# A change to a kernel

A Trainium2 kernel in raw Bass. Each change is traced through the code before it is run; then its result is given, and at the end why.

## The inputs

From the reference program:

~~~python
kernel_name = 'mk_perceiver_d1_seqx_r4_3e5853'
~~~

The reference program's inputs, by name, type and shape:

~~~text
x: float32 [16, 64, 256]
ctx_1024: float32 [16, 256, 256]
mask_BxS2_bk0: bool [16, 256]
L0_xattn_Wq: float32 [256, 256]
L0_xattn_Wkv: float32 [256, 512]
L0_xattn_Wproj: float32 [256, 256]
L0_xattn_bproj: float32 [256]
L0_attn_norm_w: float32 [256]
L0_attn_norm_b: float32 [256]
L0_attn_in_proj_w: float32 [1024, 256]
L0_attn_conv_w: float32 [512, 1, 4]
L0_attn_conv_b: float32 [512]
L0_attn_x_proj_w: float32 [33, 512]
L0_attn_dt_w: float32 [512, 1]
L0_attn_dt_b: float32 [512]
L0_attn_A_log: float32 [512, 16]
L0_attn_D_skip: float32 [512]
L0_attn_out_proj_w: float32 [256, 512]
L0_ffn_w_gate: float32 [1024, 256]
L0_ffn_w_up: float32 [1024, 256]
L0_ffn_w_down: float32 [256, 1024]
~~~

## The kernel

This version passes the check below. Parts that the changes do not touch are left out, as marked.

~~~python
from contextlib import ExitStack
import concourse.bass as bass
from concourse import mybir
ALU = mybir.AluOpType
ACT = mybir.ActivationFunctionType
AX = mybir.AxisListType.X
F32 = mybir.dt.float32
BF16 = mybir.dt.bfloat16
U8 = mybir.dt.uint8
P = 128
B, L, D = 16, 64, 256
LK = 256
H, HD = 16, 16
KD = D // P
NT = B * L // P
TK = 2 * LK
UNITS = 8
DI, DS, DC = 512, 16, 4
NC = DI // P
TG = 512
NG = B * L // TG
SG = TG // L
FI = 1024
NFI = FI // P
EPS = 1e-5
HUGE = 3.4028234663852886e38
QSCALE = HD ** -0.5
# ... lines 28 to 44 stand in the diff
LAG_INVERT, LAG_COPY_ODD, LAG_COPY_EVEN = 1, 3, 3
PE_KEYS0, PE_KEYS1, PE_QUERIES_IN, PE_QUERIES, PE_VALS0 = 0, 1, 2, 3, 4
# ... lines 47 to 49 left out
EARLY_BANKS = (5, 6, 7, 5, 6, 7, 0, 1)
# ... lines 51 to 56 left out
class Tile:
# ... lines 58 to 60 left out
        self.half = i + c // 2
# ... lines 62 to 65 left out
    def last(self):
        return self.t == NT - 1
def build(nc, x, ctx_t, mask, wq, wkv, wproj, bproj, vecs, cons, win, wall, wout, wg, wu, wd, out):
    with ExitStack() as ctx:
        def sb(name, shape, dt=F32):
            return ctx.enter_context(nc.sbuf_tensor(name, shape, dt))
        from_one = {e: [] for e in (PE, ACTE, DVE, POOL, SP)}
        def sem(name, by=None):
            s = ctx.enter_context(nc.semaphore(name))
            if by is not None:
                from_one[by].append(s)
            return s
        con = sb("con", [P, NCON])
        vec = sb("vec", [P, NVEC])
        ident = con[:, CON_ID:CON_ID + P]
# ... lines 81 to 94 left out
        xn3 = sb("xn3", [P, D])
        win_sb = sb("win_sb", [P, KD, 2 * DI])
        wall_sb = sb("wall_sb", [P, NC, P])
        wout_sb = sb("wout_sb", [P, NC, D])
        diagd = sb("diagd", [P, NC, P])
# ... lines 100 to 106 stand in the diff
        bsb = yz[:, 1]
        o_even = yz[:, 0, 0:D].rearrange("p (g q) -> p g q", g=4)
        att = yz[:, 0, D:2 * D].rearrange("p (g q) -> p g q", g=4)
        dtb = sb("dtb", [P, TG])
        bounce = nc.dram_tensor("bounce", (NG, NROWS, TG), F32).ap()
        bt = sb("bt", [P, GT, NH, HN])
# ... lines 113 to 119 left out
        both = sb("both", [P, 27648])
# ... lines 121 to 134 left out
        xn1t = first_use(25344, 256).rearrange("p (k t) -> p k t", k=KD)
        wproj_sb = first_use(25600, 512).rearrange("p (k n) -> p k n", k=KD)
# ... lines 137 to 145 stand in the diff
        f_hqb = [dtb[:, P * k:P * (k + 1)].bitcast(BF16) for k in range(2)]
        f_hqtb = [dtb[:, P * (2 + k):P * (3 + k)].bitcast(BF16).rearrange("p (k t) -> p k t", k=KD)
                  for k in range(2)]
        f_s = [sb(f"f_s{t}", [P, 16]) for t in range(NT)]
# ... lines 150 to 157 stand in the diff
        C_M2, C_CL2, C_INV2, C_A, C_OUT = range(5)
        wq3 = [w[:].rearrange("p k n -> p (k n)") for w in (wgq, wuq, wdq)]
# ... lines 160 to 163 left out
        ps = ctx.enter_context(nc.psum_tensor("ps", [P, 8 * 512], F32))
        def bank(k, n=1):
            return ps[:, 512 * k:512 * (k + n)]
        def pairs_of_scores(tile, u):
            return tile.last() or tile.t == NT - 2 and u >= 5
        def pt_bank(tile, u):
            return bank(2 + u % 2 if pairs_of_scores(tile, u) else 5 + 2 * (u % 2))
        def score_bank(tile, u):
            return bank(u % 2 if tile.last() else u % 4)
# ... lines 173 to 181 stand in the diff
        o_view = o_ps.rearrange("p (g r q) -> p g r q", g=4, r=2)
# ... lines 183 to 204 left out
        masked = sem("masked", DVE)
# ... lines 206 to 209 left out
        pt_in_sb = [sem("pt_in_sb0", ACTE), sem("pt_in_sb1", DVE)]
        pv_done = sem("pv_done", PE)
        o_even_ready, att_ready = sem("o_even_ready", DVE), sem("att_ready", DVE)
        proj_ready, y1_ready = sem("proj_ready", PE), sem("y1_ready", DVE)
        resid_ready = sem("resid_ready", POOL)
        x3t_ready, xnt_ready = sem("x3t_ready", PE), sem("xnt_ready", ACTE)
# ... lines 216 to 219 left out
        inproj_ready, z_sb = sem("inproj_ready", PE), sem("z_sb", ACTE)
        conv_step, xc_ready = sem("conv_step", DVE), sem("xc_ready", ACTE)
        z_silu = sem("z_silu", ACTE)
        pr_ready, bsb_ready = sem("pr_ready", PE), sem("bsb_ready", ACTE)
        bounced, dt_loaded, delta_ready = sem("bounced"), sem("dt_loaded"), sem("delta_ready", ACTE)
        dt_spread = sem("dt_spread", PE)
        bt_ready, bt_sb, bd_ready = sem("bt_ready", PE), sem("bt_sb", DVE), sem("bd_ready", POOL)
        u_first, u_second = sem("u_first", DVE), sem("u_second", POOL)
        ut_ready = sem("ut_ready", PE)
        ut_dve, ut_act = sem("ut_dve", DVE), sem("ut_act", ACTE)
        c_loaded = [sem(f"c_loaded{n}") for n in range(NH * GT)]
        da_zero, da_ready, da_first = sem("da_zero", POOL), sem("da_ready", ACTE), sem("da_first", ACTE)
        db_ready, h_ready = sem("db_ready", PE), sem("h_ready", DVE)
        g_ready, y_seed, y_acc = sem("g_ready", POOL), sem("y_seed", PE), sem("y_acc", PE)
        yz_ready, yzt_ready, yz_sb = sem("yz_ready", DVE), sem("yzt_ready", PE), sem("yz_sb", ACTE)
        outproj_ready, x2_ready = sem("outproj_ready", PE), sem("x2_ready", DVE)
# ... lines 236 to 239 left out
        f_hqt, f_hqt_sb = sem("f_hqt", PE), sem("f_hqt_sb", ACTE)
        f_gate, f_up, f_silu = sem("f_gate", PE), sem("f_up", PE), sem("f_silu", ACTE)
# ... lines 242 to 244 left out
        f_gq, f_gqt, f_gqt_sb = sem("f_gq", DVE), sem("f_gqt", PE), sem("f_gqt_sb", ACTE)
        f_down, f_out = sem("f_down", PE), sem("f_out", DVE)
# ... lines 247 to 249 left out
        def count(n):
            return (max(n, 0) if isinstance(n, int) else n) + 1
# ... lines 252 to 254 left out
        def lagged(tile, u, lag, first, fn, only=None):
# ... lines 256 to 263 left out
        class Half:
            def __init__(self, hu):
                self.hu, self.g, self.idx = hu, hu // (NC * NH * GT), hu // (NH * GT)
                self.c, self.nh, self.tt = self.idx % NC, hu // GT % NH, hu % GT
                self.slot = hu // GT
# ... lines 269 to 274 stand in the diff
            return bank(3 if t % 2 and t > 2 else 2)[:, 0:D]
        def inner_parts(t):
            if t < NT - 1:
                return [slice(0, FI)]
            return [slice(0, FI // 2), slice(FI // 2, FI)]
        def f_inner(n):
            return bank(5 - n).bitcast(BF16)
        block = ctx.enter_context(nc.Block())
        @block.sync
        def _(sp):
# ... lines 285 to 309 left out
            for g in range(NG):
# ... lines 311 to 320 left out
                for nh in range(NH):
                    for tt in range(GT):
# ... lines 323 to 325 left out
                        rows = bounce[g, nh * HN:(nh + 1) * HN, tt * P:(tt + 1) * P]
# ... lines 327 to 337 left out
        def _(pe):
            start(pe, PE)
            def scores(tile, u, n):
# ... lines 341 to 346 left out
                for bb in range(2):
                    for v in range(u, u + n):
                        rows = slice(32 * (v % 4), 32 * (v % 4) + 32)
# ... lines 350 to 509 left out
            def x_proj(g, c, k, free):
                pe.wait_ge(free[0], count(free[1]))
                pe.wait_ge(xc_ready, count(g * NC + c + 1))
                mm = pe.matmul(bank(k), wall_sb[:, c], xc[:, ring_x(g, c)], start=c == 0, stop=c == NC - 1)
                if c == NC - 1:
                    mm.then_inc(pr_ready, 1)
# ... lines 516 to 519 left out
            def turn_b(g, k, free):
                pe.wait_ge(free[0], count(free[1]))
                pe.wait_ge(bsb_ready, count(g + 1))
                for tt in range(GT):
                    mm = pe.matmul(bank(k)[:, tt * DS:(tt + 1) * DS], bsb[:, tt * P:(tt + 1) * P],
                                   ident[:, B_ROW:B_ROW + DS], start=True, stop=True)
                mm.then_inc(bt_ready, 1)
            def turn_u(i, k, free):
                pe.wait_ge(free[0], count(free[1]))
                if i < NC:
                    pe.wait_ge(u_first, count(i + 1))
                else:
                    pe.wait_ge(u_second, count(i - NC + 1))
# ... lines 533 to 590 stand in the diff
                for c in range(NC):
                    mm = pe.matmul(bank(k)[:, tt % 2 * D:(tt % 2 + 1) * D], yz[:, tt % 2, c * P:(c + 1) * P],
                                   wout_sb[:, c], start=c == 0, stop=c == NC - 1)
# ... lines 594 to 611 stand in the diff
                        mm = pe.matmul(bank(6 + n), f_hqtb[t % 2][:, j], wgq[:, j, n * 512:(n + 1) * 512],
                                       start=j == 0, stop=j == KD - 1)
                mm.then_inc(f_gate, 1)
            def up(t):
                if t == 0:
                    pe.wait_ge(h_ready, count(NHU - 1))
                pe.wait_ge(f_gu_ready, count(t))
                for n in range(2):
                    for j in range(KD):
                        mm = pe.matmul(bank(n), f_hqtb[t % 2][:, j], wuq[:, j, n * 512:(n + 1) * 512],
# ... lines 622 to 632 left out
            def down(t):
# ... lines 634 to 638 left out
                for n, cols in enumerate(inner_parts(t)):
                    pe.wait_ge(f_gqt_sb, count(t + 1 + n))
                    for j in range(cols.start // P, cols.stop // P):
                        mm = pe.matmul(f_down_ps(t), f_gqtb[t % 2][:, j], wdq[:, j], start=j == 0, stop=j == NFI - 1)
                mm.then_inc(f_down, 1)
# ... lines 644 to 647 left out
            x_proj(0, 2, 5, (conv_step, NC * DC))
            turn_probs(t7, 7)
            x_proj(0, 3, 5, (conv_step, NC * DC))
            values(t7, 7)
# ... lines 652 to 726 stand in the diff
            accumulate(NHU - 2)
            turn_input(2, 4)
            up(1)
            gates(2)
# ... lines 731 to 772 left out
        def _(act):
# ... lines 774 to 846 left out
            def copy_gates(g, tt, k):
                act.wait_ge(inproj_ready, count(g * 2 * NC + NC + tt + 1))
                act.activation(zst[:, g, tt], bank(k), ACT.Copy).then_inc(z_sb, 1)
# ... lines 850 to 861 left out
            def silu_gates_of(g, tt, k):
                act.wait_ge(inproj_ready, count(g * 2 * NC + NC + tt + 1))
                act.activation(zst[:, g, tt], bank(k), ACT.Silu).then_inc(z_sb, 1)
            def silu_gates(g):
                act.wait_ge(z_sb, count(g * NC + NC))
                gates = zst[:, g].rearrange("p t d -> p (t d)")
                act.activation(gates, gates, ACT.Silu).then_inc(z_silu, 1)
            def copy_pr(g, k):
                act.wait_ge(pr_ready, count(g + 1))
                act.wait_ge(bounced, 16 * g)
                act.wait_ge(bt_ready, count(g))
                act.activation(bsb, bank(k), ACT.Copy).then_inc(bsb_ready, 1)
            def softplus(g, cs, dt, ready):
# ... lines 875 to 881 stand in the diff
                act.wait_ge(da_zero, count(1))
                act.wait_ge(delta_ready, count(1))
                tts = slice(GT // 2 * half, GT // 2 * (half + 1))
                for n in range(HN):
                    act.activation(da[0].rearrange("p (a s n t) -> p a s n t", a=GT, n=HN, s=2)[:, tts, :, n, 1:L],
                                   delta[:, 0].rearrange("p (a s t) -> p a s t", a=GT, s=2)[:, tts, :, 1:L],
                                   ACT.Exp, scale=a_neg[:, 0, n:n + 1]).then_inc(da_ready if half else da_first, 1)
            def decay(sl, n):
                idx, nh = sl // NH, sl % NH
                g, c = idx // NC, idx % NC
                if n == 0:
                    if sl < 2:
                        act.wait_ge(da_zero, count(sl + 1))
                    else:
# ... lines 896 to 909 stand in the diff
                act.wait_ge(yzt_ready, count(g * GT + tt + 1))
                if g == 0 and tt < 2:
                    act.wait_ge(bt_ready, count(NG))
                    act.wait_ge(bounced, 16 * NG)
                    act.wait_ge(proj_ready, count(NT))
                else:
                    act.wait_ge(outproj_ready, count(g * GT + tt - 1))
                act.activation(yz[:, tt % 2], bank(k), ACT.Copy).then_inc(yz_sb, 1)
            def copy_input(t, k):
                act.wait_ge(f_hqt, count(t + 1))
                act.wait_ge(f_up, count(t - 1))
                act.activation(f_hqtb[t % 2].rearrange("p k t -> p (k t)"), f_turn(k), ACT.Copy
                               ).then_inc(f_hqt_sb, 1)
# ... lines 923 to 937 left out
            slot(1)
            copy_xnt(Tile(0, NT - 2))
# ... lines 940 to 974 stand in the diff
                act.wait_ge(f_gu_ready, count(t - 1))
# ... lines 976 to 982 left out
            def copy_inner(t):
                act.wait_ge(f_down, count(t - 1))
                for n, cols in enumerate(inner_parts(t)):
                    act.wait_ge(f_gqt, count(t + 1 + n))
# ... lines 987 to 995 stand in the diff
            silu_gate(2)
            copy_yz(1, 0, 2)
            round_inner(1)
            copy_yz(1, 1, 2)
# ... lines 1000 to 1026 left out
        def _(dve):
# ... lines 1028 to 1175 left out
            def late_constants():
                dve.tensor_copy(identb[:], ident).then_inc(consts, 1)
                for c in range(NC):
                    dve.tensor_scalar(diagd[:, c], ident, vec[:, VEC_D + c:VEC_D + c + 1], None, ALU.mult
# ... lines 1180 to 1190 stand in the diff
                    w = vec[:, VEC_CONVW + c * DC + tap:VEC_CONVW + c * DC + tap + 1]
                    if back == 0:
                        dve.tensor_scalar(acc, inner, w, vec[:, VEC_CONVB + c:VEC_CONVB + c + 1], ALU.mult,
                                          ALU.add).then_inc(conv_step, 1)
                    else:
                        dve.wait_ge(conv_step, count((g * NC + c) * DC + back))
                        dve.scalar_tensor_tensor(acc[:, :, back:], inner[:, :, 0:L - back], w, acc[:, :, back:],
                                                 ALU.mult, ALU.add).then_inc(conv_step, 1)
# ... lines 1199 to 1214 left out
            def scan(hu):
                e = Half(hu)
                if hu == 0:
# ... lines 1218 to 1237 stand in the diff
                dve.wait_ge(xc_ready, count(c + 1))
                dve.wait_ge(ut_ready, count(c - 1))
                dve.tensor_tensor(u_sb[:, c % 2], delta[:, c], xc[:, c], ALU.mult).then_inc(u_first, 1)
            def copy_b(g, k):
                dve.wait_ge(bt_ready, count(g + 1))
                if g:
                    dve.wait_ge(bd_ready, count(NH * GT))
# ... lines 1245 to 1251 stand in the diff
                dve.wait_ge(resid_ready, count(NT))
# ... lines 1253 to 1259 stand in the diff
            def ffn_statistics(t):
                s = f_s[t]
                dve.wait_ge(x2_ready, count(t + 1))
                dve.bn_stats(s[:, C_ST:C_ST + 6], input_row(t)).then_inc(f_st, 1)
                dve.wait_ge(f_st, count(t * 2 + 1))
                dve.sem_inc(passed, 1)
                dve.bn_aggr(s[:, C_MV:C_MV + 2], s[:, C_ST:C_ST + 6]).then_inc(f_st, 1)
            def input_scale(t):
                s = f_s[t]
                def col(c, n=1):
                    return s[:, c:c + n]
                dve.wait_ge(f_xn, count(t + 1))
                dve.tensor_reduce(col(C_M), f_h[t % 2], AX, ALU.max, apply_absolute_value=True).then_inc(f_max, 1)
                dve.wait_ge(f_max, count(t + 1))
                dve.tensor_scalar(col(C_CL), col(C_M), EPS, 1.0 / 127.0, ALU.max, ALU.mult).then_inc(f_cl, 1)
                dve.wait_ge(f_cl, count(t + 1))
                dve.reciprocal(col(C_INV), col(C_CL)).then_inc(f_inv, 1)
                dve.tensor_scalar(col(C_SG, 2), wmean[:, 0:2], col(C_CL), None, ALU.mult).then_inc(f_sgs, 1)
# ... lines 1278 to 1305 left out
            def output(t):
# ... lines 1307 to 1309 left out
                dve.scalar_tensor_tensor(f_o[t % 2][:], f_down_ps(t), f_s2[t][:, C_OUT:C_OUT + 1], input_row(t),
                                         ALU.mult, ALU.add).then_inc(f_out, 1)
# ... lines 1312 to 1318 left out
            copy_ut(0, 6)
            norm_y1(t7)
            for hu in range(NHU):
# ... lines 1322 to 1356 stand in the diff
            inner_scale(0)
            product(1)
            largest(1)
            gate(NG * NC - 1)
# ... lines 1361 to 1407 left out
        def _(pool):
# ... lines 1409 to 1442 left out
            def pool_resid(tile):
                pool.wait_ge(ln_out[1], count(tile.t + 1))
                pool.tensor_tensor(x_of(tile), y1[:], z[:], ALU.add).then_inc(resid_ready, 1)
# ... lines 1446 to 1450 left out
            t7 = Tile(0, NT - 1)
# ... lines 1452 to 1462 stand in the diff
                pool.wait_ge(h_ready, count(hu + 1))
                pool.wait_ge(c_loaded[e.block], 16 * (e.g + 1))
                pool.wait_ge(y_acc, count(hu - RING_G + 1))
                pool.tensor_tensor(g_sb[:, hu % RING_G].rearrange("p (n s t) -> p s n t", n=HN, s=2),
                                   h_sb[:, hu % RING_H].rearrange("p (s n t) -> p s n t", n=HN, s=2),
                                   cb[:, e.nh, e.tt].rearrange("p (n s t) -> p s n t", n=HN, s=2), ALU.mult
                                   ).then_inc(g_ready, 1)
            def u_of(c):
                i = NC + c
# ... lines 1472 to 1478 stand in the diff
                pool.wait_ge(f_st, count(t * 2 + 2))
                pool.tensor_tensor(s[:, C_VE:C_VE + 1], s[:, C_MV + 1:C_MV + 2], eps[:], ALU.add).then_inc(f_ve, 1)
                pool.wait_ge(f_ve, count(t + 1))
                pool.tensor_tensor(s[:, C_RS:C_RS + 1], s[:, C_VE:C_VE + 1], neg_half[:], ALU.pow).then_inc(f_rs, 1)
                if t == 0:
                    pool.wait_ge(inproj_ready, count(NG * 2 * NC))
                pool.wait_ge(f_rs, count(t + 1))
                pool.wait_ge(f_hi_ready, count(t - 1))
                pool.tensor_scalar(f_h[t % 2], resid[:, t], s[:, C_MV:C_MV + 1], s[:, C_RS:C_RS + 1], ALU.subtract,
                                   ALU.mult).then_inc(f_xn, 1)
            def round_input(t):
                pool.wait_ge(f_inv, count(t + 1))
                pool.wait_ge(f_hq, count(t - 1))
                pool.tensor_scalar(f_hi[t % 2], f_h[t % 2], f_s[t][:, C_INV:C_INV + 1], MAGIC, ALU.mult, ALU.add
                                   ).then_inc(f_hi_ready, 1)
                if t == 0:
                    pool.wait_ge(delta_ready, count(NG * NC))
                pool.wait_ge(f_hi_ready, count(t + 1))
                pool.wait_ge(f_hqt, count(t - 1))
                pool.tensor_scalar(f_hqb[t % 2], f_hi[t % 2], MAGIC, 127.0, ALU.subtract, ALU.min).then_inc(f_hq, 1)
# ... lines 1499 to 1501 left out
            for k in range(2):
                pool.memset(da[k].rearrange("p (s t) -> p s t", t=L)[:, :, 0:1], 0.0).then_inc(da_zero, 1)
            spread_b(0, 0, 0)
            rstds(1, t7)
            for b in range(1, NH * GT):
                spread_b(0, b // GT, b % GT)
            pool.wait_ge(proj_ready, count(NT))
            for hu in range(NHU - 1):
                weigh(hu)
# ... lines 1511 to 1524 stand in the diff
            round_input(3)
            normal_input(4)
            normal_input(5)
            round_input(4)
# ... lines 1529 to 1533 left out
def kernel(**inputs):
# ... lines 1535 to 1541 left out
    def rows(v):
        return per_partition(v).reshape(P, -1)
    x_proj = a["L0_attn_x_proj_w"]
    wall = np.zeros((DI, P), np.float32)
    wall[:, :DS] = x_proj[1 + DS:].T
    wall[:, DS] = x_proj[0]
    wall[:, B_ROW:B_ROW + DS] = x_proj[1:1 + DS].T
    head = np.arange(P)
# ... lines 1550 to 1556 stand in the diff
        "ctx_t": a["ctx_1024"].reshape(NT, TK, KD, P).transpose(0, 3, 2, 1),
        "mask": np.broadcast_to(a["mask_BxS2_bk0"].reshape(1, B * LK), (P, B * LK)),
# ... lines 1559 to 1582 left out
~~~

## The check

Each version is built for the chip and then run in the instruction-level simulator with its race detector on. The run must end, and the outputs must be finite and agree with the reference within bounds. A version can fail by a data race, a semaphore race, a deadlock, NaN or inf, wrong values, a read of memory that it has not written, or a refusal by the build. The simulator fills memory that was never written with NaN and refuses most reads of bytes that still belong to an earlier tile. The race detector takes semaphore waits and drains, with what follows from them, as order. Queue order serves between TensorE's matmuls and transposes, except in the row-tile case below; on another engine it does not order a compute instruction's write after an earlier compute instruction's read, whatever the distance. It also counts as data races, when nothing orders them, two engines on one PSUM bank and 32-partition quadrant, reads included; two matmuls from different row tiles of one tiling mode into one bank and quadrant; and two Pool instructions in which different Q7 cores both read or both write the same 16 partitions, the cores being counted from each operand's start partition. A wait on an engine's compute instruction covers its earlier compute instructions. Most reads of SBUF or PSUM bytes last written under another tensor's name are refused, padding included.

## Change 1, to the kernel above

~~~diff
--- before.py
+++ after.py
@@ -28,17 +28,21 @@
 MAGIC = 12582912.0
 VEC_CONVW, VEC_CONVB, VEC_DTW, VEC_DTB, VEC_D, VEC_ALOG, VEC_NW, VEC_NB = 0, 16, 20, 24, 28, 32, 96, 98
 NVEC = 100
-CON_ID, CON_PAR, CON_M64 = 0, 128, 130
+QR = 32
+CON_ID, CON_PAR, CON_BAND = 0, 128, 130
 NROWS = DS + 1
-NCON = CON_M64 + L
+NCON = CON_BAND + QR
 B_ROW = 96
 NH, GT = 2, TG // P
 HN = DS // NH
 HU = 2 * HN * L
 NHU = NG * NC * NH * GT
 NSLOT = NG * NC * NH
-RING_H, RING_G, RING_X = 3, 3, 5
-LAG_ACC = 3
+NB = NHU // 2
+RING_H, RING_G, RING_X, RING_D = 4, 4, 6, 5
+INFLOW_BANKS = (2, 6, 0)
+Y_BANK, SPARE_BANK = 5, 4
+LAG_ACC = 5
 PE, ACTE, DVE, POOL, SP = "tensor", "scalar", "vector", "pool", "sync"
 LAG_TURN, LAG_VALUES = 1, 2
 W_SUM, W_MEAN, W_SCALE, W_CLIP, W_BF16 = 2, 3, 4, 5, 6
@@ -100,7 +104,7 @@
         a_neg = sb("a_neg", [P, NC, DS])
         zst = sb("zst", [P, NG, GT, DI])
         xc = sb("xc", [P, RING_X, TG])
-        delta = sb("delta", [P, RING_X, TG])
+        delta = sb("delta", [P, RING_D, TG])
         u_sb = sb("u_sb", [P, 2, TG])
         ones = u_sb[:, 0, 0:P]
         yz = sb("yz", [P, 2, TG])
@@ -137,9 +141,9 @@
         bproj_sb = first_use(26112, 256)
         da = [both[:, 4096 * k:4096 * (k + 1)] for k in range(2)]
         cb = both[:, 8192:16384].rearrange("p (h t n) -> p h t n", h=NH, t=GT)
-        bd = both[:, 16384:20480].rearrange("p (h t n) -> p h t n", h=NH, t=GT)
-        h_sb = both[:, 20480:23552].rearrange("p (k n) -> p k n", k=RING_H)
-        g_sb = both[:, 23552:26624].rearrange("p (k n) -> p k n", k=RING_G)
+        bd = both[:, 16384:18432].rearrange("p (h t n) -> p h t n", h=NH, t=GT)
+        h_sb = both[:, 18432:22528].rearrange("p (k n) -> p k n", k=RING_H)
+        g_sb = both[:, 22528:26624].rearrange("p (k n) -> p k n", k=RING_G)
         ut = both[:, 26624:27648].rearrange("p (i t d) -> p i t d", i=2, t=GT)
         f_h = [xnt[:, 0, D * k:D * (k + 1)] for k in range(2)]
         f_hi = [xnt[:, 1, D * k:D * (k + 1)] for k in range(2)]
@@ -150,8 +154,9 @@
         f_sg = [xc[:, 2 * k:2 * k + 2].rearrange("p a t -> p (a t)") for k in range(2)]
         f_gu = [zst[:, 0, 2 * k:2 * k + 2].rearrange("p a t -> p (a t)") for k in range(2)]
         f_gi = [delta[:, 2 * k:2 * k + 2].rearrange("p a t -> p (a t)") for k in range(2)]
-        f_gqb = [bd[:, 0, k].bitcast(BF16) for k in range(2)]
-        f_gqtb = [bd[:, 1, k].bitcast(BF16).rearrange("p (k t) -> p k t", k=NFI) for k in range(2)]
+        f_gqb = [both[:, 16384 + 512 * k:16896 + 512 * k].bitcast(BF16) for k in range(2)]
+        f_gqtb = [both[:, 17408 + 512 * k:17920 + 512 * k].bitcast(BF16).rearrange("p (k t) -> p k t", k=NFI)
+                  for k in range(2)]
         f_o = [y1, z]
         (C_ST, C_MV, C_VE, C_RS, C_M, C_CL, C_INV, C_SG, C_SU) = (0, 6, 8, 9, 10, 11, 12, 13, 14)
         f_s2 = [sb(f"f_s2{t}", [P, 5]) for t in range(NT)]
@@ -173,9 +178,11 @@
         def x1t_bank(tile):
             return 7 if tile.first() else 6
         def x3t_bank(tile):
-            return 7 if tile.t >= NT - 2 else 6
+            return SPARE_BANK if tile.t >= NT - 2 else 6
         def proj_bank(tile):
-            return bank(7 if tile.last() else 4)[:, 0:D]
+            return bank(4)[:, 0:D]
+        def inflow_bank(hu):
+            return INFLOW_BANKS[hu % 3]
         def kv_bank(tile, odd):
             return bank(5 if tile.first() and odd else 6)
         o_ps = bank(4)
@@ -269,6 +276,10 @@
                 self.block = self.nh * GT + self.tt
         def ring_x(g, c):
             return (g * NC + c) % RING_X
+        def ring_d(g, c):
+            return (g * NC + c) % RING_D
+        def bursts(rounds):
+            return (max(rounds, 0) + 1) // 2
         def f_turn(k):
             return bank(k)[:, 0:P].bitcast(BF16)
         def f_down_ps(t):
@@ -533,58 +544,58 @@
                 for tt in range(GT):
                     mm = pe.transpose(bank(k)[:, tt * P:(tt + 1) * P], u_sb[:, i % 2, tt * P:(tt + 1) * P], ident)
                 mm.then_inc(ut_ready, 1)
-            def seed(i):
+            def seed(i, tts):
                 if i == 0:
-                    pe.wait_ge(att_ready, count(NT))
-                elif i == 1:
                     pe.wait_ge(bsb_ready, count(1))
                 else:
-                    pe.wait_ge(yz_ready, count(i - 1))
+                    pe.wait_ge(yz_ready, count(i))
                 pe.wait_ge(consts, N_LATE_CONSTS)
                 pe.wait_ge(xc_ready, count(i + 1))
-                for tt in range(GT):
-                    mm = pe.matmul(bank(4 + i % 2)[:, tt * P:(tt + 1) * P],
+                for tt in tts:
+                    mm = pe.matmul(bank(Y_BANK)[:, tt * P:(tt + 1) * P],
                                    xc[:, i % RING_X, tt * P:(tt + 1) * P], diagd[:, i % NC],
                                    start=tt == 0, stop=False, skip_group_check=True)
-                mm.then_inc(y_seed, 1)
-            def inflow(hu):
-                e = Half(hu)
-                if hu < 2:
-                    pe.wait_ge(masked, count(NT * 16))
-                    pe.wait_ge(pt_in_sb[0], count(NT * 4))
-                    pe.wait_ge(pt_in_sb[1], count(NT * 4))
-                    pe.wait_ge(delta_ready, count(1))
-                pe.wait_ge(h_ready, count(hu - 1))
-                if e.idx in (2, 3):
-                    pe.wait_ge(ut_act, count(e.idx - 1))
-                else:
-                    pe.wait_ge(ut_dve, count(e.idx + 1 if e.idx < 2 else e.idx - 1))
-                pe.wait_ge(bd_ready, count(e.g * NH * GT + e.block + 1))
-                for s in range(2):
-                    mm = pe.matmul(bank(2 * (hu % 2) + s), ut[L * s:L * (s + 1), e.idx % 2, e.tt],
-                                   bd[L * s:L * (s + 1), e.nh, e.tt], start=True, stop=True)
-                mm.then_inc(db_ready, 1)
-            def accumulate(hu):
+                if tts[-1] == GT - 1:
+                    mm.then_inc(y_seed, 1)
+            def inflow(k, phase):
+                e = Half(2 * k)
+                if phase == 0:
+                    if k == 0:
+                        pe.wait_ge(masked, count(NT * 16))
+                        pe.wait_ge(pt_in_sb[0], count(NT * 4))
+                        pe.wait_ge(pt_in_sb[1], count(NT * 4))
+                        pe.wait_ge(delta_ready, count(1))
+                    pe.wait_ge(h_ready, count(2 * k - 1))
+                    if e.idx in (2, 3):
+                        pe.wait_ge(ut_act, count(e.idx - 1))
+                    else:
+                        pe.wait_ge(ut_dve, count(e.idx + 1 if e.idx < 2 else e.idx - 1))
+                    pe.wait_ge(bd_ready, count(e.g * NH * GT + e.block + 2))
+                for q in range(P // QR):
+                    sq, th = q // 2, q % 2
+                    hu = 2 * k + (th + phase) % 2
+                    tt = hu % GT
+                    rows = slice(QR * q, QR * (q + 1))
+                    mm = pe.matmul(bank(inflow_bank(hu) + sq).rearrange("p (n h t) -> p n h t", n=HN, h=2)[:, :, th],
+                                   ut[rows, e.idx % 2, tt], bd[rows, e.nh, tt].rearrange("p (n t) -> p n t", n=HN),
+                                   start=True, stop=True, skip_group_check=True)
+                if phase == 1:
+                    mm.then_inc(db_ready, 1)
+            def accumulate(hu, ns=range(HN)):
                 e = Half(hu)
                 pe.wait_ge(g_ready, count(hu + 1))
-                for n in range(HN):
-                    mm = pe.matmul(bank(4 + e.idx % 2)[:, e.tt * P:(e.tt + 1) * P], g_sb[:, hu % RING_G, n * P:(n + 1) * P], ident, start=False,
-                                   stop=e.nh == NH - 1 and n == HN - 1, is_transpose=True, skip_group_check=True)
-                mm.then_inc(y_acc, 1)
+                for n in ns:
+                    mm = pe.matmul(bank(Y_BANK)[:, e.tt * P:(e.tt + 1) * P], g_sb[:, hu % RING_G, n * P:(n + 1) * P], ident,
+                                   start=False, stop=e.nh == NH - 1 and n == HN - 1, is_transpose=True,
+                                   skip_group_check=True)
+                if ns[-1] == HN - 1:
+                    mm.then_inc(y_acc, 1)
             def turn_gated(g, tt, k, free):
                 pe.wait_ge(free[0], count(free[1]))
                 pe.wait_ge(yz_ready, count(g * NC + NC))
                 for c in range(NC):
                     tr = pe.transpose(bank(k)[:, c * P:(c + 1) * P], zst[:, g, tt, c * P:(c + 1) * P], ident)
                 tr.then_inc(yzt_ready, 1)
-            def out_proj(g, half, k, free):
-                pe.wait_ge(free[0], count(free[1]))
-                for tt in (2 * half, 2 * half + 1):
-                    pe.wait_ge(yz_sb, count(g * GT + tt + 1))
-                    for c in range(NC):
-                        mm = pe.matmul(bank(k)[:, tt % 2 * D:(tt % 2 + 1) * D], yz[:, tt % 2, c * P:(c + 1) * P],
-                                       wout_sb[:, c], start=c == 0, stop=c == NC - 1)
-                    mm.then_inc(outproj_ready, 1)
             def out_proj_of(g, tt, k):
                 pe.wait_ge(x2_ready, count(g * GT + tt // 2 * 2))
                 pe.wait_ge(yz_sb, count(g * GT + tt + 1))
@@ -594,18 +605,17 @@
                 mm.then_inc(outproj_ready, 1)
             def turn_input(t, k):
                 pe.wait_ge(f_hq, count(t + 1))
-                if t < 2:
+                if t == 0:
                     pe.wait_ge(x2_ready, count(GT))
-                    pe.wait_ge(ut_dve, count(NG * NC - 2))
                 else:
                     pe.wait_ge(f_hqt_sb, count(t))
-                if t == 2:
-                    pe.wait_ge(yz_ready, count(NG * NC - 1))
                 for j in range(KD):
                     tr = pe.transpose(f_turn(k)[:, j * P:(j + 1) * P], f_hqb[t % 2][:, j * P:(j + 1) * P], identb[:])
                 tr.then_inc(f_hqt, 1)
             def gates(t):
-                pe.wait_ge(f_hqt_sb, count(max(t + 1, 2)))
+                pe.wait_ge(f_hqt_sb, count(t + 1))
+                if t == 0:
+                    pe.wait_ge(h_ready, count(NHU - 2))
                 pe.wait_ge(f_silu, count(t))
                 for n in range(2):
                     for j in range(KD):
@@ -652,75 +662,89 @@
             pe.wait_ge(pt_in_sb[0], count(NT * 4))
             spread_dt(2)
             turn_b(0, 3, (pt_in_sb[1], NT * 4))
-            pe.wait_ge(z_sb, count(NC))
             project(t7)
             turn_u(0, 6, (z_sb, NC))
-            for hu in range(NHU):
-                inflow(hu)
-                if hu == 1:
-                    seed(0)
-                if hu == 2:
-                    seed(1)
-                if hu >= LAG_ACC:
-                    accumulate(hu - LAG_ACC)
-                if hu == 6:
-                    turn_u(1, 6, (ut_dve, 1))
-                if hu == 3:
+            for k in range(NB):
+                inflow(k, 0)
+                if k < 2:
+                    seed(0, (k,))
+                elif k == 2:
+                    seed(0, (2, 3))
+                else:
+                    accumulate(2 * k - LAG_ACC, range(0, HN // 2))
+                inflow(k, 1)
+                if k > 2:
+                    accumulate(2 * k - LAG_ACC, range(HN // 2, HN))
+                    if k % 4 == 2:
+                        seed(k // 4, range(GT))
+                if k >= 2:
+                    accumulate(2 * k - LAG_ACC + 1)
+                if k == 1:
                     pe.wait_ge(y1_ready, count(NT))
                     scan_in(Tile(0, NT - 2))
-                if hu == 7:
-                    pe.wait_ge(xnt_ready, count(NT * 2 - 2))
+                if k == 2:
+                    turn_u(1, SPARE_BANK, (xnt_ready, 2 * (NT - 1)))
+                if k == 3:
+                    pe.wait_ge(ut_dve, count(2))
                     scan_in(t7)
-                if hu == 8:
-                    turn_u(2, 6, (ut_dve, 2))
-                if hu == 9:
-                    in_proj(1, 0, 7, (xnt_ready, NT * 2))
-                if hu == 10:
-                    in_proj(1, 1, 6, (ut_act, 1))
-                if hu == 12:
-                    in_proj(1, 2, 7, (conv_step, (NC + 1) * DC))
-                if hu == 13:
-                    in_proj(1, 3, 6, (conv_step, (NC + 2) * DC))
-                if hu == 16:
-                    turn_u(3, 6, (conv_step, (NC + 4) * DC))
-                if hu in (16, 17, 18, 19):
-                    x_proj(1, hu - 16, 7, (conv_step, (NC + 3) * DC))
-                if hu == 21:
-                    turn_b(1, 6, (ut_act, 2))
-                if hu == 22:
-                    in_proj(1, 4, 7, (bsb_ready, 2))
-                if hu == 23:
-                    in_proj(1, 5, 6, (bt_sb, 2))
-                if hu == 24:
-                    in_proj(1, 6, 7, (z_sb, NC + 1))
-                if hu == 26:
-                    in_proj(1, 7, 6, (z_sb, NC + 2))
-                if hu == 27:
-                    turn_u(4, 7, (z_sb, NC + 3))
-                if hu == 34:
-                    turn_u(5, 6, (z_sb, 2 * NC))
-                if hu == 40:
-                    turn_u(6, 7, (ut_dve, 3))
-                if hu == 43:
-                    turn_gated(0, 0, 7, (ut_dve, 5))
-                    turn_gated(0, 1, 6, (ut_dve, 4))
-                if hu == 44:
-                    out_proj(0, 0, 7, (yz_sb, 1))
-                if hu == 45:
-                    turn_gated(0, 2, 6, (yz_sb, 2))
-                if hu == 46:
-                    turn_gated(0, 3, 7, (x2_ready, 2))
-                if hu == 47:
-                    out_proj(0, 1, 6, (yz_sb, 3))
-                if hu == 49:
-                    turn_u(7, 7, (yz_sb, 4))
-                if hu % (NH * GT) == 5 and NH * GT <= hu < NHU - NH * GT:
-                    seed(hu // (NH * GT) + 1)
-                if hu == 53:
-                    turn_input(0, 6)
-                    turn_input(1, 7)
-                if hu == 60:
-                    gates(0)
+                if k == 4:
+                    in_proj(1, 0, SPARE_BANK, (xnt_ready, NT * 2))
+                if k == 5:
+                    in_proj(1, 1, SPARE_BANK, (conv_step, (NC + 1) * DC))
+                if k == 6:
+                    turn_u(2, SPARE_BANK, (conv_step, (NC + 2) * DC))
+                if k == 7:
+                    in_proj(1, 2, SPARE_BANK, (ut_act, 1))
+                if k == 8:
+                    in_proj(1, 3, SPARE_BANK, (conv_step, (NC + 3) * DC))
+                if k == 9:
+                    turn_u(3, SPARE_BANK, (conv_step, (NC + 4) * DC))
+                if k in (10, 11):
+                    x_proj(1, 2 * (k - 10), SPARE_BANK, (ut_act, 2))
+                    x_proj(1, 2 * (k - 10) + 1, SPARE_BANK, (ut_act, 2))
+                if k == 12:
+                    turn_b(1, SPARE_BANK, (bsb_ready, 2))
+                if k == 13:
+                    in_proj(1, 4, SPARE_BANK, (bt_sb, 2))
+                if k == 14:
+                    turn_u(4, SPARE_BANK, (z_sb, NC + 1))
+                if k == 15:
+                    in_proj(1, 5, SPARE_BANK, (ut_dve, 3))
+                if k == 16:
+                    in_proj(1, 6, SPARE_BANK, (z_sb, NC + 2))
+                if k == 17:
+                    in_proj(1, 7, SPARE_BANK, (z_sb, NC + 3))
+                if k == 18:
+                    turn_u(5, SPARE_BANK, (z_sb, 2 * NC))
+                if k == 19:
+                    turn_gated(0, 0, SPARE_BANK, (ut_dve, 4))
+                if k == 21:
+                    turn_gated(0, 1, SPARE_BANK, (yz_sb, 1))
+                if k == 22:
+                    turn_u(6, SPARE_BANK, (yz_sb, 2))
+                if k == 23:
+                    pe.wait_ge(ut_dve, count(5))
+                    out_proj_of(0, 0, SPARE_BANK)
+                if k == 24:
+                    out_proj_of(0, 1, SPARE_BANK)
+                if k == 25:
+                    turn_u(7, SPARE_BANK, (x2_ready, 2))
+                if k == 26:
+                    turn_gated(0, 2, SPARE_BANK, (ut_dve, 6))
+                if k == 27:
+                    turn_gated(0, 3, SPARE_BANK, (yz_sb, 3))
+                if k == 28:
+                    pe.wait_ge(yz_sb, count(4))
+                    out_proj_of(0, 2, SPARE_BANK)
+                if k == 29:
+                    out_proj_of(0, 3, SPARE_BANK)
+                if k == 30:
+                    turn_input(0, SPARE_BANK)
+                if k == 31:
+                    turn_input(1, SPARE_BANK)
+            accumulate(NHU - 5)
+            accumulate(NHU - 4)
+            gates(0)
             accumulate(NHU - 3)
             gates(1)
             up(0)
@@ -875,7 +899,7 @@
                 act.wait_ge(ready[0], ready[1])
                 act.wait_ge(u_first, count(g * NC))
                 for c in cs:
-                    act.activation(delta[:, ring_x(g, c)], dt, ACT.Softplus,
+                    act.activation(delta[:, ring_d(g, c)], dt, ACT.Softplus,
                                    scale=vec[:, VEC_DTW + c:VEC_DTW + c + 1],
                                    bias=vec[:, VEC_DTB + c:VEC_DTB + c + 1]).then_inc(delta_ready, 1)
             def decay_first(half):
@@ -896,14 +920,14 @@
                         act.wait_ge(h_ready, count(GT * (sl - 1)))
                     act.wait_ge(delta_ready, count(idx + 1))
                 act.activation(da[sl % 2].rearrange("p (a s n t) -> p a s n t", a=GT, n=HN, s=2)[:, :, :, n, 1:L],
-                               delta[:, idx % RING_X].rearrange("p (a s t) -> p a s t", a=GT, s=2)[:, :, :, 1:L],
+                               delta[:, idx % RING_D].rearrange("p (a s t) -> p a s t", a=GT, s=2)[:, :, :, 1:L],
                                ACT.Exp, scale=a_neg[:, c, nh * HN + n:nh * HN + n + 1]).then_inc(da_ready, 1)
             def slot(sl):
                 for n in range(HN):
                     decay(sl, n)
             def copy_ut(i, k):
                 act.wait_ge(ut_ready, count(i + 1))
-                act.wait_ge(db_ready, count(NH * GT * (i - 1)))
+                act.wait_ge(db_ready, count(bursts(NH * GT * (i - 1))))
                 act.activation(ut[:, i % 2].rearrange("p t d -> p (t d)"), bank(k), ACT.Copy
                                ).then_inc(ut_act, 1)
             def copy_yz(g, tt, k):
@@ -940,35 +964,36 @@
             softplus(0, range(1, NC), dtb[:], (dt_loaded, 16))
             slot(2)
             copy_xnt(Tile(0, NT - 1))
-            copy_ut(2, 6)
             slot(3)
+            copy_ut(2, SPARE_BANK)
             slot(4)
+            slot(5)
             for c in range(NC):
                 silu_xc(1, c)
-            copy_ut(3, 6)
-            slot(5)
-            copy_pr(1, 7)
+            copy_ut(3, SPARE_BANK)
             slot(6)
-            copy_gates(1, 0, 7)
+            copy_pr(1, SPARE_BANK)
+            slot(7)
             softplus(1, range(NC), dtb[:], (dt_loaded, 32))
-            copy_gates(1, 1, 6)
-            copy_gates(1, 2, 7)
-            slot(7)
-            copy_gates(1, 3, 6)
+            copy_gates(1, 0, SPARE_BANK)
             slot(8)
+            copy_gates(1, 1, SPARE_BANK)
+            copy_gates(1, 2, SPARE_BANK)
             slot(9)
+            copy_gates(1, 3, SPARE_BANK)
             silu_gates(1)
             slot(10)
+            copy_yz(0, 0, SPARE_BANK)
             slot(11)
-            copy_yz(0, 0, 7)
-            copy_yz(0, 1, 6)
-            copy_yz(0, 2, 6)
-            copy_yz(0, 3, 7)
-            for sl in range(12, NSLOT - 1):
-                slot(sl)
-            copy_input(0, 6)
-            copy_input(1, 7)
-            slot(NSLOT - 1)
+            copy_yz(0, 1, SPARE_BANK)
+            slot(12)
+            slot(13)
+            copy_yz(0, 2, SPARE_BANK)
+            slot(14)
+            copy_yz(0, 3, SPARE_BANK)
+            slot(15)
+            copy_input(0, SPARE_BANK)
+            copy_input(1, SPARE_BANK)
             def silu_gate(t):
                 act.wait_ge(f_gate, count(t + 1))
                 act.wait_ge(f_sgs, count(t + 1))
@@ -987,9 +1012,9 @@
                     act.activation(f_gqtb[t % 2].rearrange("p k t -> p (k t)")[:, cols], f_inner(n)[:, cols], ACT.Copy
                                    ).then_inc(f_gqt_sb, 1)
             act.wait_ge(y_seed, count(NG * NC))
+            act.wait_ge(u_second, count(NC))
             silu_gate(0)
-            act.wait_ge(u_second, count(NC))
-            act.wait_ge(db_ready, count(NHU))
+            act.wait_ge(db_ready, count(NB))
             silu_gate(1)
             copy_input(2, 4)
             round_inner(0)
@@ -1180,11 +1205,11 @@
                                       ).then_inc(consts, 1)
             def convolve(g, c):
                 acc = xc[:, ring_x(g, c)].rearrange("p (s t) -> p s t", s=SG)
-                inner = bank(7 - c % 2 if g else EARLY_BANKS[c]).rearrange("p (s t) -> p s t", s=SG)
+                inner = bank(SPARE_BANK if g else EARLY_BANKS[c]).rearrange("p (s t) -> p s t", s=SG)
                 dve.wait_ge(inproj_ready, count(g * 2 * NC + c + 1))
-                if g and c:
-                    dve.wait_ge(y_seed, count(c))
-                    dve.wait_ge(u_first, count(c))
+                if g and c > 1:
+                    dve.wait_ge(y_seed, count(c - 1))
+                    dve.wait_ge(u_first, count(c - 1))
                     dve.wait_ge(pr_ready, count(1))
                 for back in range(DC):
                     tap = DC - 1 - back
@@ -1218,20 +1243,20 @@
                     dve.wait_ge(v_ready[1], count(NT))
                     dve.wait_ge(q_ready, count(NT))
                     dve.wait_ge(w_step, 6)
-                dve.wait_ge(db_ready, count(hu + 1))
+                dve.wait_ge(db_ready, count(hu // 2 + 1))
                 if hu < GT // 2:
                     dve.wait_ge(da_first, count(HN))
                 else:
                     dve.wait_ge(da_ready, count(HN * (e.slot + 1)))
                 dve.wait_ge(g_ready, count(hu - RING_H + 1))
                 dve.tensor_tensor_scan(h_sb[:, hu % RING_H], da[e.slot % 2][:, e.tt * HU:(e.tt + 1) * HU],
-                                       bank(2 * (hu % 2), 2), 0.0, ALU.mult, ALU.add).then_inc(h_ready, 1)
+                                       bank(inflow_bank(hu), 2), 0.0, ALU.mult, ALU.add).then_inc(h_ready, 1)
             def gate(i):
                 g, c = i // NC, i % NC
                 dve.wait_ge(y_acc, count(NH * GT * (i + 1)))
                 dve.wait_ge(*((z_silu, count(g)) if g else (z_sb, count(NC))))
                 gates = zst[:, g, :, c * P:(c + 1) * P]
-                dve.tensor_tensor(gates, bank(4 + i % 2).rearrange("p (t d) -> p t d", t=GT), gates, ALU.mult
+                dve.tensor_tensor(gates, bank(Y_BANK).rearrange("p (t d) -> p t d", t=GT), gates, ALU.mult
                                   ).then_inc(yz_ready, 1)
             def u_of(c):
                 dve.wait_ge(delta_ready, count(c + 1))
@@ -1245,7 +1270,7 @@
                 dve.tensor_copy(bt[:].rearrange("p t h n -> p (t h n)"), bank(k)[:, 0:GT * DS]).then_inc(bt_sb, 1)
             def copy_ut(i, k):
                 dve.wait_ge(ut_ready, count(i + 1))
-                dve.wait_ge(db_ready, count(NH * GT * (i - 1)))
+                dve.wait_ge(db_ready, count(bursts(NH * GT * (i - 1))))
                 dve.tensor_copy(ut[:, i % 2].rearrange("p t d -> p (t d)"), bank(k)
                                 ).then_inc(ut_dve, 1)
             def add_scan(g, half):
@@ -1253,7 +1278,7 @@
                 for tt in (2 * half, 2 * half + 1):
                     r = resid[:, g * GT + tt]
                     dve.wait_ge(outproj_ready, count(g * GT + 2 * half + 2))
-                    dve.tensor_tensor(r, bank((6 if half else 7) if g == 0 else 3)
+                    dve.tensor_tensor(r, bank(SPARE_BANK if g == 0 else 3)
                                       [:, tt % 2 * D:(tt % 2 + 1) * D], r, ALU.add).then_inc(x2_ready, 1)
             def input_row(t):
                 return resid[:, t]
@@ -1322,35 +1347,27 @@
                 scan(hu)
                 if hu in (3, 5, 9):
                     u_of((3, 5, 9).index(hu) + 1)
-                if hu == 6:
-                    copy_ut(1, 6)
                 if hu == 4:
+                    copy_ut(1, SPARE_BANK)
                     norm_z(t7)
-                if hu in (9, 10, 13, 14):
-                    c = (9, 10, 13, 14).index(hu)
-                    convolve(1, c)
+                if hu in (9, 11, 14, 15):
+                    convolve(1, (9, 11, 14, 15).index(hu))
                 if hu % (NH * GT) == 3 and hu > NH * GT:
                     gate(hu // (NH * GT) - 1)
-                if hu == 21:
-                    copy_b(1, 6)
-                if hu == 28:
-                    copy_ut(4, 7)
-                if hu == 35:
-                    copy_ut(5, 6)
-                if hu == 41:
-                    copy_ut(6, 7)
-                if hu == 44:
+                if hu == 24:
+                    copy_b(1, SPARE_BANK)
+                if hu in (29, 37, 45, 51):
+                    copy_ut(4 + (29, 37, 45, 51).index(hu), SPARE_BANK)
+                if hu == 49:
                     add_scan(0, 0)
-                if hu == 47:
+                if hu == 59:
                     add_scan(0, 1)
-                if hu == 50:
-                    copy_ut(7, 7)
-                if hu in (45, 46, 49, 50):
-                    ffn_statistics((45, 46, 49, 50).index(hu))
-                if hu in (48, 51):
-                    input_scale((48, 51).index(hu))
+                if hu in (50, 52, 60, 61):
+                    ffn_statistics((50, 52, 60, 61).index(hu))
+                if hu in (54, 56):
+                    input_scale((54, 56).index(hu))
             dve.wait_ge(yzt_ready, count(GT))
-            dve.wait_ge(db_ready, count(NHU))
+            dve.wait_ge(db_ready, count(NB))
             input_scale(2)
             product(0)
             largest(0)
@@ -1452,11 +1469,11 @@
             def spread_b(g, nh, tt):
                 pool.wait_ge(bt_sb, count(g + 1))
                 if g:
-                    pool.wait_ge(db_ready, count((NC - 1) * NH * GT + nh * GT + tt + 1))
+                    pool.wait_ge(db_ready, count(bursts((NC - 1) * NH * GT + nh * GT + tt + 1)))
                 pool.tensor_tensor(
                     bd[:, nh, tt].rearrange("p (n t) -> p n t", n=HN),
-                    con[:, CON_M64:CON_M64 + L].unsqueeze(1).broadcast_to([P, HN, L]),
-                    bt[:, tt, nh].unsqueeze(2).broadcast_to([P, HN, L]),
+                    con[:, CON_BAND:CON_BAND + QR].unsqueeze(1).broadcast_to([P, HN, QR]),
+                    bt[:, tt, nh].unsqueeze(2).broadcast_to([P, HN, QR]),
                     ALU.mult).then_inc(bd_ready, 1)
             def weigh(hu):
                 e = Half(hu)
@@ -1472,7 +1489,7 @@
                 pool.wait_ge(delta_ready, count(i + 1))
                 pool.wait_ge(xc_ready, count(i + 1))
                 pool.wait_ge(ut_ready, count(i - 1))
-                pool.tensor_tensor(u_sb[:, c % 2], delta[:, ring_x(1, c)], xc[:, ring_x(1, c)], ALU.mult
+                pool.tensor_tensor(u_sb[:, c % 2], delta[:, ring_d(1, c)], xc[:, ring_x(1, c)], ALU.mult
                                    ).then_inc(u_second, 1)
             def normal_input(t):
                 s = f_s[t]
@@ -1511,14 +1528,14 @@
                 if hu == 2:
                     rstds(2, t7)
                     pool_resid(t7)
-                if hu in (23, 24, 36, 39):
-                    u_of((23, 24, 36, 39).index(hu))
-                if 27 <= hu < 27 + NH * GT:
-                    spread_b(1, (hu - 27) // GT, (hu - 27) % GT)
-                if hu in (46, 47, 53):
-                    normal_input((46, 47, 53).index(hu))
-                if hu in (49, 51):
-                    round_input((49, 51).index(hu))
+                if hu in (24, 31, 36, 42):
+                    u_of((24, 31, 36, 42).index(hu))
+                if 23 <= hu < 23 + NH * GT:
+                    spread_b(1, (hu - 23) // GT, (hu - 23) % GT)
+                if hu in (48, 50, 60):
+                    normal_input((48, 50, 60).index(hu))
+                if hu in (53, 55):
+                    round_input((53, 55).index(hu))
             round_input(2)
             weigh(NHU - 1)
             normal_input(3)
@@ -1550,7 +1567,7 @@
     cons = np.concatenate([
         np.eye(P),
         head[:, None] // HD % 2 == np.arange(2)[None],
-        head[:, None] % L == np.arange(L)[None],
+        head[:, None] % QR == np.arange(QR)[None],
     ], axis=1).astype(np.float32)
     arrays = {
         "x": a["x"].reshape(B * L, D),
~~~

### Trace

1. Hunks in order.
   - Constants: QR=32, a band mask replaces the 64-wide one, rings H4/G4/X6/D5, inflow banks (2,6,0), Y_BANK 5, SPARE_BANK 4, LAG_ACC 5.
   - Buffers: `delta` gets its own ring. `bd` halves to 16384:18432, `h_sb` moves to 18432:22528, `g_sb` to 22528:26624. The FFN views follow.
   - Banks: `x3t_bank` and `proj_bank` move to 4. Helpers `inflow_bank`, `ring_d` and `bursts` appear.
   - TensorE: `seed` takes tiles, `inflow(k, phase)` uses four row tiles, `accumulate` can be halved, `out_proj` goes, the schedule runs by k, and `turn_input` and `gates` waits change.
   - ScalarE, VectorE and Pool: new positions, bank 4, `bursts` in the db_ready waits, and the host mask.

2. What is the semaphore base? `count(n)` is n+1. `xc_ready, count(g * NC + c + 1)` guards item c, so the base is one and `count(n)` means n increments done. Thus `h_ready, count(2 * k - 1)` means scans 0..2k-2 are done.

3. Inflow layout.
   - Phase 0: q0 writes hu 2k bank A, q1 writes hu 2k+1 bank B, q2 writes A+1, q3 writes B+1. Phase 1 swaps the two hu.
   - Each bank receives h=0 and h=1 once, 8×32 columns each, 512 in all.
   - `bd[rows]` carries row%32 == t, so the column is s, n, 32h+t, the (s n t) layout of the scan.
   - Each `start=True` clears bits, not data, and neither half accumulates, so the second phase does not damage the first.
   - Partition starts 0, 32, 64 and 96 are legal row tiles, and both operands share them.

4. Do different row tiles meet in one bank? Within a phase the four banks differ. Between phases A changes from q0 to q1. For k=0 `seed(0, (0,))` stands between, for k=1 `(1,)`, for k=2 `(2, 3)`, and later four transposes of `accumulate`. All are full-array instructions of another tiling mode, which queue order serves on both sides. From k phase 1 to k+1 phase 0, bank A was last written by q1 and is written by q1 again (hu 2k+3). Bank C was last written by q0 and is again. Closed.

5. Inflow banks against VectorE. hu 2k reuses the bank of 2k-3, and 2k+1 that of 2k-2. Both scans are covered by step 2, and scan 2k-1 reads the third pair. `db_ready` rises only after phase 1; scan hu waits hu//2+1. For hu 0, 1 and 63 these are 1, 1 and 32, matching NB.

6. First use of these banks. Bank 6 holds turn_u(0), and `ut_dve` count(1) closes it. Gates sat in 6, 7, 0 and 1; turn_u(0) waits `(z_sb, NC)`, so the removed `z_sb` wait is replaced before inflow. Bank 2 is closed by `delta_ready`, bank 3 by `bd_ready` through bt_sb. Bank 5 was x_proj's and `bsb_ready` closes it. Bank 4 after project(t7) is closed by `y1_ready, count(NT)`.

7. Single Y bank. At k=6 accumulate(7) completes idx 0, seed(1) waits yz_ready 1, then accumulate(8) runs. gate(0) follows scan 11, which needs inflow 5, and y_acc 8, issued before seed(1). No cycle. At k=30 seed(7) waits gate(6) at hu 59, served by inflow 29. The loop ends with accumulate(58), and 59..63 follow. Seed parts 1 to 3 use `start=False` on bits cleared by tt 0.

8. Bank 4 chain. scan_in(6), xnt 14, turn_u(1), ut_dve 2, scan_in(7), xnt 16, in_proj 0, conv, in_proj 1, conv, turn_u(2), ut_act 1, in_proj 2, conv, in_proj 3, conv, turn_u(3), ut_act 2, x_proj, bsb 2, turn_b, bt_sb 2, in_proj 4, z 5, turn_u(4), ut_dve 3, in_proj 5..7 by z 6 and 7, z 8, turn_u(5), ut_dve 4, gated 0 and 1 by yz_sb, turn_u(6), ut_dve 5, out_proj, x2 2, turn_u(7), ut_dve 6, gated 2 and 3, out_proj, x2 4, turn_input. Each next write names the previous reader.

9. Can that chain stall?
   - copy_ut(1) at hu 4 needs turn_u(1) at k=2 and u_first 2 from hu 3; it does not need inflow 3.
   - convolve(1,2) at hu 14 needs k=7; convolve(1,3) at hu 15 needs k=8, whose inflow wants only scan 14.
   - copy_b at hu 24 needs k=12. Pool's spread at hu 23 follows weigh(23), while scan 24 needs only 21 products.
   - add_scan at hu 49 needs k=24, and at 59 needs k=29.
   - Pool normal_input(0) at 48 waits on VectorE at 50, which needs g_ready 47. normal_input(1) at 50 waits on hu 52, needing 49. round_input(1) at 55 waits on 56, needing 53.
   
   All are satisfied.

10. Rings. xc idx 6 and 7 take slots 0 and 1: `y_seed, count(c - 1)` gives 1 and 2, `u_first` likewise, and `pr_ready` covers x_proj. c=0 and 1 use fresh slots 4 and 5. delta idx 5, 6, 7 overwrite 0, 1, 2. Does ScalarE order its own earlier reads? slot(7) waits for 24 scans. Scan 23 waited for da_ready of slot 5, the last reader of idx 2, so the order follows; VectorE's reads are closed by u_first 4.

11. `bursts`: copy_ut(2) gets 4 (hu 0..7), copy_ut(7) gets 24 (hu 0..47). spread_b block 0 gets 13, covering hu 24 and 25; blocks 2 and 4 get 14 and 15. Inflow k=16 waits bd_ready 10, both tiles of the pair.

12. Moved `h_sb` and `g_sb`. Early tenants of 18432:20480 are left out, but they were guarded for Pool's bd writes. That order reaches VectorE through bd_ready, inflow and db_ready. Columns 22528:23552 were guarded for VectorE; Pool's weigh waits h_ready. Ring distances are hu-3 for both, right for four slots.

13. Tail. gates(0) writes 6 and 7 after 62 scans, and hu 61 was bank 6. up(0) writes 0 and 1 after 63, and hu 62 was bank 0. hu 63 is still bank 2. `f_sg` slots 0 and 1 hold xc idx 6 and 7; the `u_second` wait now stands before silu_gate(0), beside `y_seed`. `f_gqb` and `f_gqtb` lie in bd, behind `db_ready, count(NB)`. SBUF grows by about 1.9 KB net; the total cannot be formed.

14. Weighing: no fault found. The riskiest access is the phase swap of row tiles in one bank, closed by the full-array seed or accumulate between phases. The remaining risk lies in the left-out lines and the SBUF total. The forecast is a pass.

Verdict before the run: it passes the check (chance of passing: 82 in 100).

### Result

The version failed with a data race.

~~~text
PsumBankConflict: PSUM bank conflict (core 0): PE WRITE(ps) and the earlier PE WRITE(ps) both use PSUM bank 6, partitions 0-31, and nothing orders them: the earlier instruction is PE instruction #844 and engine PE is only synchronized with PE instructions through #842. PSUM collision: two Tensor Engine matmuls from different row tiles (stationary operands at SBUF partitions 32 and 0, tiling mode 32x128) write the same PSUM bank quadrant (partitions 0-127 and 0-127) without ordering. The PE array runs different row tiles of one tiling mode concurrently; on trn2 this is NRT error 1004 (PSUM_COLLISION) at 4 or more fp32 columns per matmul and silently wrong sums at 1-2 columns.
Prior Instruction I-1388 :  PE Matmult out=[dt.float32@ps_set+3104:[[4096, 128], [64, 8], [1, 32]]] in=[dt.float32@both_set+901376:[[27648, 32], [1, 256]], dt.float32@both_set+911488:[[27648, 32], [1, 128]]] start_tensor_calc=True stop_tensor_calc=True tile_size=(32, 128) tile_position=(32, 0) 
Current Instruction I-1395 :  PE Matmult out=[dt.float32@ps_set+3072:[[4096, 128], [64, 8], [1, 32]]] in=[dt.float32@both_set+16640:[[27648, 32], [1, 256]], dt.float32@both_set+26752:[[27648, 32], [1, 128]]] start_tensor_calc=True stop_tensor_calc=True tile_size=(32, 128) tile_position=(0, 0) 
~~~

## Trying a fix

The message names two writes of bank 6: earlier, stationary operand at partition 32, output 3104; current, partition 0, output 3072. Both read `bd` at column 16640 and `ut` at 26752, so both belong to tile 1, and the distance from I-1388 to I-1395 fits k=0: q=1 of phase 0, q=2, q=3, three waits, one `seed` matmul, then q=0 of phase 1. `(th + phase) % 2` returns hu 1 to the same bank from another row tile. PE is synchronized only through #842, before #844; a full-array matmul between the phases is no wait. Every k has this swap in all four banks. A repair needs phase 0's completion before phase 1. The two 32-row halves must meet in one bank, so reordering cannot serve; a semaphore on phase 0's last matmul can.

~~~diff
--- before.py
+++ after.py
@@ -238,4 +238,5 @@
         da_zero, da_ready, da_first = sem("da_zero", POOL), sem("da_ready", ACTE), sem("da_first", ACTE)
         db_ready, h_ready = sem("db_ready", PE), sem("h_ready", DVE)
+        db_half = sem("db_half", PE)
         g_ready, y_seed, y_acc = sem("g_ready", POOL), sem("y_seed", PE), sem("y_acc", PE)
         yz_ready, yzt_ready, yz_sb = sem("yz_ready", DVE), sem("yzt_ready", PE), sem("yz_sb", ACTE)
@@ -572,4 +573,6 @@
                         pe.wait_ge(ut_dve, count(e.idx + 1 if e.idx < 2 else e.idx - 1))
                     pe.wait_ge(bd_ready, count(e.g * NH * GT + e.block + 2))
+                else:
+                    pe.wait_ge(db_half, count(k + 1))
                 for q in range(P // QR):
                     sq, th = q // 2, q % 2
@@ -580,6 +583,5 @@
                                    ut[rows, e.idx % 2, tt], bd[rows, e.nh, tt].rearrange("p (n t) -> p n t", n=HN),
                                    start=True, stop=True, skip_group_check=True)
-                if phase == 1:
-                    mm.then_inc(db_ready, 1)
+                mm.then_inc(db_ready if phase else db_half, 1)
             def accumulate(hu, ns=range(HN)):
                 e = Half(hu)
~~~

Each phase 0 adds one to `db_half` at its last matmul, which covers the three before it, and phase 1 waits for k+1 such increments. All four swapped banks are then ordered. Between different k, `h_ready` follows `db_ready`, so reused banks are ordered already. The wait names earlier work of its own queue and cannot deadlock. Risks are the left-out start-up code for the new semaphore, likely generic over `from_one`, and a second fault in the long bank 4 schedule. A pass is more likely. Chance of passing: 80 in 100.

The patched version passed the check.

The run confirms that ordering phase 0 before phase 1 removes the conflict; the version was not run on a chip. The patch orders the two phases for every k and all four banks, so their row tiles can no longer overlap. If the full-array matmul between them already keeps them apart on a chip, the wait only satisfies the check. That `db_half` starts up like the other semaphores was a guess at left-out code, which the pass bears out.

## Why change 1 failed

The check's stated rule decides the case: queue order serves between TensorE's matmuls and transposes, "except in the row-tile case below", two matmuls from different row tiles of one tiling mode into one bank and quadrant. Before the change, each bank of an `inflow` was written by one row tile, and `h_ready` ordered its reuse.

The PSUM page of the Trainium skill measures error 1004 for two row tiles writing one bank and quadrant at once. Whether the seed prevents that overlap on a chip is not shown, so harm there is unclear.

The trace in hindsight. Step 4 went wrong. It saw the swap, that "Between phases A changes from q0 to q1" (the message reports the mirror case, bank B from q1 to q0), and closed it with "full-array instructions of another tiling mode, which queue order serves on both sides". That chained two queue-order edges, q-tile to seed and seed to q-tile, into an order between two row tiles. The check grants queue order only outside that row-tile case, and otherwise counts waits and drains "with what follows from them". A matmul in the queue is neither.

The printed code shows no wait that could serve. `seed(0, (0,))` waits on `bsb_ready`, `consts` and `xc_ready`, and none of them reports an inflow matmul of that round. In later rounds `accumulate(2 * k - LAG_ACC, range(0, HN // 2))` waits on products of older halves. The patched version supplies the missing wait.

Step 4's second part holds: from round to round each bank returns to the row tile that last wrote it, and `h_ready` orders the reuse as well. Step 14 named this swap as the riskiest access, yet rested it on the same unsupported line. The recounts in steps 5, 7, 10, 11 and 13 agree with the code.

To carry over. When matmuls of different row tiles of one tiling mode write one PSUM bank and quadrant in turn, look for a semaphore wait or a drain, direct or through other engines, that covers the first before the second. A full-array matmul queued between them does not count as order for this check.
